# A change to a kernel

A Trainium2 kernel in raw Bass. Each change is traced through the code before it is run; then its result is given, and at the end why.

## The inputs

From the reference program:

~~~python
kernel_name = 'mk_vit_tower_d1_tok_img256_r4_409429'
~~~

The reference program's inputs, by name, type and shape:

~~~text
x: float32 [32, 64, 64, 3]
L0_tok_input_grid: float32 [64, 64, 2]
L0_tok_P_w: float32 [5, 32]
L0_tok_P_b: float32 [32]
L0_tok_spec_wr: float32 [4, 32, 32, 16, 16]
L0_tok_spec_wi: float32 [4, 32, 32, 16, 16]
L0_tok_conv_w: float32 [4, 32, 32, 3, 3]
L0_tok_conv_b: float32 [4, 32]
L0_tok_Q1_w: float32 [32, 32]
L0_tok_Q1_b: float32 [32]
L0_tok_Q2_w: float32 [32, 1]
L0_tok_Q2_b: float32 [1]
L0_attn_W: float32 [64, 64]
L0_ffn_hl_w: float32 [4, 16, 64]
L0_ffn_hl_b: float32 [4, 16]
L0_ffn_wq: float32 [4, 4, 16, 16]
L0_ffn_wk: float32 [4, 16, 16]
L0_ffn_wv: float32 [4, 16, 16]
L0_ffn_gate_w: float32 [4, 4, 64]
L0_ffn_gate_b: float32 [4, 4]
L0_ffn_ln_g: float32 [16]
L0_ffn_ln_b: float32 [16]
L0_ffn_fc1_w: float32 [16, 16]
L0_ffn_fc1_b: float32 [16]
L0_ffn_fc2_w: float32 [16, 16]
L0_ffn_fc2_b: float32 [16]
L0_ffn_fnorm_g: float32 [16]
L0_ffn_fnorm_b: float32 [16]
L0_ffn_fgate_w: float32 [4, 64]
~~~

## The kernel

This version passes the check below. Parts that the changes do not touch are left out, as marked.

~~~python
from contextlib import ExitStack
import numpy as np
import concourse.bass as bass
from concourse import mybir
F32 = mybir.dt.float32
F32R = mybir.dt.float32r
ALU = mybir.AluOpType
ACT = mybir.ActivationFunctionType
AX = mybir.AxisListType
ds = bass.ds
B, H, W = 32, 64, 64
C = 32
NL = 4
MODES = 16
G = 32
PITCH = G + 1
ROW = 2 * PITCH
AREA = PITCH * ROW
PAIRS = B // 2
HALF = G * G // 2
XIN = 20
def dft_constants():
    th = 2 * np.pi / H
    ex = np.zeros((2, 2, G, 2, 2, MODES))
    ey = np.zeros((2, 2, G, 2, 2, MODES, 2))
    iy = np.zeros((4, MODES, 2, 2, 2, 4, 16, 2))
    ix = np.zeros((4, 2, 2, 4, 2, 2, 2, 2, G))
    k, g = np.arange(MODES), np.arange(G)
    for s in range(2):
        a = th * np.outer(2 * g + s, k)
        for r in range(2):
            ex[s, r, :, r, 0] = np.cos(a)
            ex[s, r, :, r, 1] = -np.sin(a)
    for r in range(2):
        a = th * np.outer(2 * g + r, k)
        for b in range(2):
            ey[b, r, :, 0, b, :, 0] = np.cos(a)
            ey[b, r, :, 0, b, :, 1] = -np.sin(a)
            ey[b, r, :, 1, b, :, 0] = np.sin(a)
            ey[b, r, :, 1, b, :, 1] = np.cos(a)
    ih = np.arange(16)
    for q in range(4):
        for il in range(2):
            for r in range(2):
                a = th * np.outer(k, 4 * ih + 2 * il + r)
                iy[q, :, 0, 0, il, q, :, r] = np.cos(a)
                iy[q, :, 1, 0, il, q, :, r] = -np.sin(a)
                iy[q, :, 0, 1, il, q, :, r] = np.sin(a)
                iy[q, :, 1, 1, il, q, :, r] = np.cos(a)
        for kyb in range(4):
            ky = 4 * q + kyb
            w = (1.0 if ky == 0 else 2.0) / (H * W)
            for s in range(2):
                a = th * ky * (2 * g + s)
                for b in range(2):
                    for il in range(2):
                        ix[q, 0, il, kyb, b, s, il, b] = w * np.cos(a)
                        ix[q, 1, il, kyb, b, s, il, b] = -w * np.sin(a)
    parts = [ex.reshape(128, 64), ey.reshape(128, 128), iy.reshape(128, 512), ix.reshape(128, 256)]
    return np.concatenate(parts, axis=1).astype(np.float32)
def build(nc, xin_d, pw_d, pb_d, dft_d, spec_d, conv_d, convb_d, q1w_d, q1b_d, q2w_d, q2b_d, tail_d, onehot_d, causal_d, out_d):
    x_d = nc.dram_tensor("activations", [PAIRS, 128, G * ROW], F32, kind="Internal").ap()
    h_d = nc.dram_tensor("tower_out", [PAIRS, 4, 2 * G * G], F32, kind="Internal").ap()
    build_tower(nc, xin_d, pw_d, pb_d, dft_d, spec_d, conv_d, convb_d, q1w_d, q1b_d, q2w_d, q2b_d, x_d, h_d)
    build_tail(nc, h_d, tail_d, onehot_d, causal_d, out_d)
def build_tower(nc, xin_d, pw_d, pb_d, dft_d, spec_d, conv_d, convb_d, q1w_d, q1b_d, q2w_d, q2b_d, x_d, h_d):
    with ExitStack() as ctx:
        def sb(name, shape, dt=F32):
            return ctx.enter_context(nc.sbuf_tensor(name, shape, dt))
        def sem(name):
            return ctx.enter_context(nc.semaphore(name))
# ... lines 72 to 75 left out
        ix = dft[:, 704:960].rearrange("p (s n) -> p s n", s=2)
        pw = sb("pw", [128, 128])
        pb = sb("pb", [128, 1])
        q1w = sb("q1w", [128, 128])
        q1b = sb("q1b", [128, 1])
        q2w = sb("q2w", [128, 4])
        q2b = sb("q2b", [128, 1])
        conv_bias = sb("conv_bias", [128, NL])
        bias_now = sb("bias_now", [128, 1])
        conv_stage = sb("conv_stage", [128, 4, 128])
        conv_hi = sb("conv_hi", [128, 4, 128], F32R)
        conv_lo = sb("conv_lo", [128, 4, 128], F32R)
        shared = sb("shared", [128, 4 * B * C])
        xin = shared[:].rearrange("p (k m n) -> p k m n", k=2, m=2)
        x_now = sb("x_now", [128, 2, 2 * G, PITCH])
        halo = sb("halo", [128, AREA])
        halo_hi = sb("halo_hi", [128, 2, AREA], F32R)
        halo_lo = sb("halo_lo", [128, 2, AREA], F32R)
        xt = sb("xt", [128, 2 * G, C])
        ft = sb("ft", [128, 2 * MODES, C])
        spec = sb("spec", [128, 4, 2 * MODES, 4, B])
        wspec = sb("wspec", [128, 4 * MODES, 3, C])
        zt = shared[:].rearrange("p (k b o) -> p k b o", k=4, b=B)
        vt = sb("vt", [128, 2, 16, 2, C])
        biased = sb("biased", [128, 2, HALF])
        hbiased = ft[:].rearrange("p a c -> p (a c)").rearrange("p (u n) -> p u n", u=2)
        hid = xt[:].rearrange("p i c -> p (i c)").rearrange("p (u n) -> p u n", u=4)
        h_now = sb("h_now", [128, 2, HALF])
        psum = ctx.enter_context(nc.psum_tensor("psum", [128, 8, HALF], F32))
        acc = [psum[:, 0, :], psum[:, 1, :]]
        vp = psum[:, 2:4, :].rearrange("p a b -> p (a b)")
        fxp = psum[:, 4:6, :]
        ap_ = psum[:, 6, 0:256]
        yp = psum[:, 7, :]
        zp = psum[:, :, :].rearrange("p a b -> p (a b)")
        s_const = sem("s_const")
        s_const2 = sem("s_const2")
        s_zero = sem("s_zero")
        s_past = sem("s_past")
        s_zhalo = sem("s_zhalo")
        s_zxin = sem("s_zxin")
        s_zspec = sem("s_zspec")
        s_xin = [sem("s_xin0"), sem("s_xin1")]
        s_acc = sem("s_acc")
        s_bias = sem("s_bias")
        s_x = sem("s_x")
        s_store = [sem("s_store0"), sem("s_store1")]
        s_raw = sem("s_raw")
        s_hi = sem("s_hi")
        s_lo = sem("s_lo")
        s_xt = sem("s_xt")
        s_fx = sem("s_fx")
        s_ft = sem("s_ft")
        s_fy = sem("s_fy")
        s_spec = sem("s_spec")
        s_w = sem("s_w")
        s_neg = sem("s_neg")
        s_cw = sem("s_cw")
        s_cwhi = sem("s_cwhi")
# ... lines 135 to 146 left out
        parts = [slice(0, AREA // 2), slice(AREA // 2, AREA)]
        def reached(eng, which, n):
            if not (isinstance(n, int) and n <= 0):
                eng.wait_ge(which, n)
        def over_pairs(eng, pair, after=None):
            pair(0, 0, True)
            pair(1, 1, False)
            with eng.Fori(1, PAIRS // 2) as it:
                pair(it * 2, 0, False)
                pair(it * 2 + 1, 1, False)
        def over_layers(eng, layer):
            with eng.Fori(0, NL - 1) as l:
                layer(l, False)
            layer(NL - 1, True)
        @block.sync
        def _(sp):
            for dst, src in ((pw[:], pw_d), (pb[:], pb_d), (dft[:], dft_d)):
                sp.dma_start(dst, src).then_inc(s_const, 16)
            sp.wait_ge(s_zxin, 1)
            def load_pair(p, k):
                for m in range(2):
                    sp.dma_start(xin[0:XIN, k, m:m + 1, :],
                                 xin_d[:, ds(p * 2 + m, 1), :]).then_inc(s_xin[k], 16)
            load_pair(0, 0)
            load_pair(1, 1)
            for dst, src in ((q1w[:], q1w_d), (q1b[:], q1b_d), (q2w[:], q2w_d), (q2b[:], q2b_d),
                             (conv_bias[:], convb_d)):
                sp.dma_start(dst, src).then_inc(s_const2, 16)
            sp.dma_start(wspec[:, :, 1:3, :], spec_d[0]).then_inc(s_w, 16)
            sp.dma_start(conv_stage[:], conv_d[0]).then_inc(s_cw, 16)
            with sp.Fori(1, PAIRS // 2) as it:
                for k in range(2):
                    sp.wait_ge(s_acc, it * 8 + (4 * k - 4))
                    load_pair(it * 2 + k, k)
            def load_halo(p):
                for s in range(2):
                    for r in range(2):
                        n = G * ROW - (s and r)
                        off = r * ROW + s
                        d = (1 - s) * 64 + (1 - r) * 32
                        g = s * 64 + r * 32
                        sp.dma_start(halo[d:d + 32, off:off + n],
                                     x_d[ds(p, 1), g:g + 32, 0:n].rearrange("a p n -> (a p) n")
                                     ).then_inc(s_raw, 16)
            def layer(l, last):
                for k in range(2):
                    sp.wait_ge(s_store[k], (l + 1) * (16 * PAIRS // 2))
                sp.sem_inc(s_past, 1)
                sp.wait_ge(s_acc, (l + 1) * (4 * PAIRS))
                sp.wait_ge(s_zhalo, 1)
                load_halo(0)
                if not last:
                    sp.wait_ge(s_mix, l + 1)
                    sp.dma_start(wspec[:, :, 1:3, :],
                                 spec_d[ds(l + 1, 1)].rearrange("a p n t o -> (a p) n t o")).then_inc(s_w, 16)
                    sp.wait_ge(s_cwlo, l + 1)
                    sp.wait_ge(s_cwhi, l + 1)
                    sp.dma_start(conv_stage[:],
                                 conv_d[ds(l + 1, 1)].rearrange("a p s n -> (a p) s n")).then_inc(s_cw, 16)
                with sp.Fori(1, PAIRS) as p:
                    sp.wait_ge(s_hi, l * B + p * 2)
                    sp.wait_ge(s_lo, l * B + p * 2)
                    load_halo(p)
            over_layers(sp, layer)
        @block.gpsimd
        def _(pool):
            nc.gpsimd.memset(x_now[:, :, :, G:PITCH], 0.0).then_inc(s_zero, 1)
            nc.gpsimd.memset(spec[:, :, 0:MODES], 0.0).then_inc(s_zspec, 1)
            nc.gpsimd.memset(halo[:], 0.0).then_inc(s_zhalo, 1)
            def store_pair(T, p, k):
                pool.wait_ge(s_x, T * 4 + 4)
                pool.dma_start(x_d[ds(p, 1)].rearrange("a p n -> (a p) n"),
                               x_now[:, k].rearrange("p i j -> p (i j)")).then_inc(s_store[k], 16)
            def negate(l):
                pool.wait_ge(s_w, (l + 1) * 16)
                pool.sem_inc(s_past, 1)
                nc.gpsimd.tensor_scalar(wspec[:, :, 0, :], wspec[:, :, 2, :], -1.0, None,
                                        ALU.mult).then_inc(s_neg, 1)
            negate(0)
            with pool.Fori(0, PAIRS // 2) as it:
                for k in range(2):
                    store_pair(it * 2 + k, it * 2 + k, k)
            with pool.Fori(0, NL - 1) as l:
                negate(l + 1)
                with pool.Fori(0, PAIRS // 2) as it:
                    for k in range(2):
                        store_pair(l * PAIRS + (it * 2 + (k + PAIRS)), it * 2 + k, k)
            with pool.Fori(0, PAIRS // 2) as it:
                for k in range(2):
                    pool.wait_ge(s_h, it * 2 + k + 1)
                    for u in range(4):
                        pool.dma_start(h_d[ds(it * 2 + k, 1), :, HALF * u:HALF * u + HALF]
                                       .rearrange("a p n -> (a p) n"),
                                       h_now[32 * u:32 * u + 4, k, :]).then_inc(s_hst[k], 16)
            for k in range(2):
                pool.wait_ge(s_hst[k], PAIRS // 2 * 4 * 16)
                pool.wait_ge(s_store[k], NL * PAIRS // 2 * 16)
        @block.tensor
        def _(pe):
            mm = nc.tensor.matmul
            def rows_forward(T):
                pe.wait_ge(s_xt, T * 2 + 2)
                reached(pe, s_ft, T)
                for m in range(2):
                    for h in range(2):
                        z = mm(fxp[64 * m:64 * m + 64, h, :], ex, xt[:, 32 * h + m:32 * h + 32:2, :],
                               start=True, stop=True)
                z.then_inc(s_fx, 1)
            def columns_forward(T):
                pe.wait_ge(s_ft, T + 1)
                reached(pe, s_spec, T)
                for kyb in range(4):
                    for ri in range(2):
                        for h in range(2):
                            k0 = ri * MODES + 4 * kyb + 2 * h
                            z = mm(ap_[64 * h:64 * h + 64, 64 * kyb:64 * kyb + 64],
                                   ft[:, k0:k0 + 2, :].rearrange("p a c -> p (a c)"), ey[:, ri, :],
                                   start=(ri == 0), stop=(ri == 1))
                z.then_inc(s_fy, 1)
            def project(T, k, first):
                pe.wait_ge(s_xin[k], (T + (2 - k)) * 16)
                for u in range(4):
                    if not (first and u < 2):
                        pe.wait_ge(s_x, T * 4 + (u - 1))
                    mm(acc[u % 2], pw[:], xin[:, k, :, 256 * u:256 * u + 256].rearrange("p m (i j) -> p i m j", j=G),
                       start=True, stop=True).then_inc(s_acc, 1)
                    if u == 1 and not first:
                        rows_forward(T - 1)
                if not first:
                    columns_forward(T - 1)
            pe.wait_ge(s_const, 16 * 3)
            pe.wait_ge(s_zxin, 1)
            over_pairs(pe, project)
            rows_forward(PAIRS - 1)
            columns_forward(PAIRS - 1)
            pe.wait_ge(s_const2, 16 * 5)
            def mix(l):
                pe.wait_ge(s_spec, (l + 1) * PAIRS)
                pe.wait_ge(s_neg, l + 1)
                pe.wait_ge(s_x, (l + 1) * (4 * PAIRS))
                pe.sem_inc(s_past, 1)
                for kx in range(MODES):
                    for im in range(2):
                        col = (2 * kx + im) * 128
                        for ri in range(2):
                            for kyb in range(4):
                                z = mm(zp[32 * kyb:32 * kyb + 32, col:col + 128],
                                       wspec[:, kyb * MODES + kx, 1 + im - ri, :],
                                       spec[:, kyb, 2 * kx + ri].rearrange("p q b -> p (q b)"),
                                       start=(ri == 0), stop=(ri == 1))
                z.then_inc(s_mix, 1)
            def columns_back(l, p):
                for m in range(4):
                    z = mm(vp[:, 256 * m:256 * m + 256], iy[:, m, :],
                           zt[:, :, ds(p * 2, 2), :].rearrange("p k b o -> p k (b o)"), start=True, stop=True)
                z.then_inc(s_v, 1)
            def conv_units(l, p, k, units):
                T = l * PAIRS + p
                for u in units:
                    pe.wait_ge(s_x, T * 4 + (4 * PAIRS + u - 1))
                    if u == 0:
                        pe.wait_ge(s_hi, T * 2 + 2)
                        pe.wait_ge(s_lo, T * 2 + 2)
                    first = True
                    for wts, img in ((conv_hi, halo_hi), (conv_lo, halo_hi), (conv_hi, halo_lo)):
                        grid = img[:, k].rearrange("p (i j) -> p i j", j=PITCH)
                        for t in range(4):
                            di, dj = t // 2, t % 2
                            mm(acc[u % 2], wts[:, t, :], grid[:, 16 * u + 2 * di:16 * u + 2 * di + 16, dj:dj + G],
                               start=first, stop=False, skip_group_check=True)
                            first = False
                    if u == 0:
                        pe.wait_ge(s_vt, T + 1)
                    for ih in range(4):
                        for s in range(2):
                            z = mm(acc[u % 2][64 * s:64 * s + 64, 128 * ih:128 * ih + 128],
                                   vt[:, k, 4 * u + ih].rearrange("p r o -> p (r o)"), ix[:, s, :],
                                   start=False, stop=True, skip_group_check=True)
                    z.then_inc(s_acc, 1)
            def head_hidden(p, k):
                for u in range(4):
                    pe.wait_ge(s_x, p * 4 + (NL * PAIRS * 4 + u + 1))
                    if u >= 2:
                        pe.wait_ge(s_hid, p * 4 + (u - 1))
                    mm(fxp[:, u % 2, :], q1w[:], x_now[:, k, 16 * u:16 * u + 16, 0:G],
                       start=True, stop=True).then_inc(s_h1, 1)
            def head_out(p):
                pe.wait_ge(s_hid, p * 4 + 4)
                reached(pe, s_h, p)
                for u in range(4):
                    z = mm(yp[32 * u:32 * u + 4, :], q2w[:], hid[:, u, :], start=True, stop=True)
                z.then_inc(s_y, 1)
            def layer(l, last):
# ... lines 340 to 342 left out
                pe.wait_ge(s_cwlo, l + 1)
                def pair(p, k, first):
                    columns_back(l, p)
                    conv_units(l, p, k, (0, 1))
                    if last and not first:
                        head_hidden(p - 1, 1 - k)
                    elif not first:
                        rows_forward(l * PAIRS + p + (PAIRS - 1))
                    conv_units(l, p, k, (2, 3))
                    if last and not first:
                        head_out(p - 1)
                    elif not first:
                        columns_forward(l * PAIRS + p + (PAIRS - 1))
                over_pairs(pe, pair)
                if last:
                    head_hidden(PAIRS - 1, 1)
                    head_out(PAIRS - 1)
                else:
                    rows_forward(l * PAIRS + (2 * PAIRS - 1))
                    columns_forward(l * PAIRS + (2 * PAIRS - 1))
            over_layers(pe, layer)
        @block.scalar
        def _(act):
            copy = nc.scalar.activation
            def spectrum(T, b):
                act.wait_ge(s_fy, T + 1)
                for q in range(4):
                    g = slice(32 * q, 32 * q + 32)
                    z = copy(spec[g, :, :, q, ds(b, 2)],
                             ap_[g, :].rearrange("p (k b f) -> p k f b", k=4, b=2), ACT.Identity)
                z.then_inc(s_spec, 1)
            def project(T, k, first):
                for u in range(4):
                    act.wait_ge(s_acc, T * 4 + u + 1)
                    if u == 0 and not (isinstance(T, int) and T < 2):
                        act.wait_ge(s_store[k], (T - k) * 8)
                        act.wait_ge(s_xt, T * 2 - 2)
                    copy(x_now[:, k, 16 * u:16 * u + 16, 0:G],
                         acc[u % 2].rearrange("p (i j) -> p i j", j=G), ACT.Identity,
                         bias=pb[:]).then_inc(s_x, 1)
                if not first:
                    spectrum(T - 1, T * 2 - 2)
            act.wait_ge(s_const, 16 * 3)
            act.wait_ge(s_zero, 1)
            act.wait_ge(s_zspec, 2)
            over_pairs(act, project)
            spectrum(PAIRS - 1, B - 2)
            act.wait_ge(s_const2, 16 * 5)
            def split_hi(T, k, m):
                act.wait_ge(s_raw, (T + 1) * 64)
                act.wait_ge(s_acc, T * 4 + (4 * PAIRS - 4))
                copy(halo_hi[:, k, parts[m]], halo[:, parts[m]], ACT.Identity).then_inc(s_hi, 1)
            def add_bias(T, u):
                act.wait_ge(s_acc, T * 4 + (4 * PAIRS + u + 1))
                copy(biased[:, u % 2, :], acc[u % 2], ACT.Identity, bias=bias_now[:]).then_inc(s_bias, 1)
            def head_bias(p, u):
                act.wait_ge(s_h1, p * 4 + u + 1)
                copy(hbiased[:, u % 2, :], fxp[:, u % 2, :], ACT.Identity, bias=q1b[:]).then_inc(s_h1b, 1)
            def head_read(p, k, early):
                act.wait_ge(s_y, p + 1)
                if not early:
                    act.wait_ge(s_hst[k], (p - k) * 32)
                for u in range(4):
                    z = copy(h_now[32 * u:32 * u + 4, k, :], yp[32 * u:32 * u + 4, :], ACT.Identity,
                             bias=q2b[32 * u:32 * u + 4, :])
                z.then_inc(s_h, 1)
            def layer(l, last):
                act.wait_ge(s_cw, (l + 1) * 16)
                act.wait_ge(s_acc, (l + 1) * (4 * PAIRS))
                copy(conv_hi[:], conv_stage[:], ACT.Identity).then_inc(s_cwhi, 1)
                act.wait_ge(s_cwlo, l + 1)
                split_hi(l * PAIRS, 0, 0)
                split_hi(l * PAIRS, 0, 1)
                def pair(p, k, first, more=True):
                    T = l * PAIRS + p
                    add_bias(T, 0)
                    add_bias(T, 1)
                    if last and not first:
                        for u in range(4):
                            head_bias(p - 1, u)
                    if more:
                        split_hi(T + 1, 1 - k, 0)
                    add_bias(T, 2)
                    add_bias(T, 3)
                    if more:
                        split_hi(T + 1, 1 - k, 1)
                    if last and not first:
                        head_read(p - 1, 1 - k, isinstance(p, int) and p < 3)
                    elif not first:
                        spectrum(T + (PAIRS - 1), p * 2 - 2)
                pair(0, 0, True)
                pair(1, 1, False)
                with act.Fori(1, PAIRS // 2 - 1) as it:
                    pair(it * 2, 0, False)
                    pair(it * 2 + 1, 1, False)
                pair(PAIRS - 2, 0, False)
                pair(PAIRS - 1, 1, False, more=False)
                if last:
                    for u in range(4):
                        head_bias(PAIRS - 1, u)
                    head_read(PAIRS - 1, 1, False)
                else:
                    spectrum(l * PAIRS + (2 * PAIRS - 1), B - 2)
            over_layers(act, layer)
        @block.vector
        def _(dve):
            vec = nc.vector
            vec.memset(shared[:], 0.0).then_inc(s_zxin, 1)
            vec.memset(spec[:, :, MODES:2 * MODES], 0.0).then_inc(s_zspec, 1)
            def turn_x(T, k, h):
                dve.wait_ge(s_x, T * 4 + 2 * h + 2)
                reached(dve, s_fx, T)
                vec.transpose(xt[:, 32 * h:32 * h + 32, :],
                              x_now[:, k, 32 * h:32 * h + 32, 0:G]).then_inc(s_xt, 1)
            def turn_rows(T):
                dve.wait_ge(s_fx, T + 1)
                reached(dve, s_fy, T)
                vec.transpose(ft[:].rearrange("p k c -> p c k"),
                              fxp.rearrange("p a b -> p (a b)").rearrange("p (i c) -> p c i", c=C)
                              ).then_inc(s_ft, 1)
            def project(T, k, first):
                turn_x(T, k, 0)
                if not first:
                    turn_rows(T - 1)
                turn_x(T, k, 1)
            over_pairs(dve, project)
            turn_rows(PAIRS - 1)
            def split_lo(T, k, m):
                dve.wait_ge(s_hi, T * 2 + m + 1)
                dve.wait_ge(s_acc, T * 4 + (4 * PAIRS - 4))
                vec.tensor_tensor(halo_lo[:, k, parts[m]], halo[:, parts[m]], halo_hi[:, k, parts[m]].bitcast(F32),
                                  ALU.subtract).then_inc(s_lo, 1)
            def leaky(out, src, **kw):
                return vec.scalar_tensor_tensor(out=out, in0=src, scalar=0.01, in1=src, op0=ALU.mult, op1=ALU.max)
            def activate(T, l, last, p, k, u):
                dve.wait_ge(s_bias, T * 4 + u + 1)
                if u == 0:
                    early = isinstance(p, int) and p < 2
                    if not last or early:
                        dve.wait_ge(s_store[k], (T + (PAIRS - k)) * 8)
                    else:
                        dve.wait_ge(s_h1, p * 4 - 4)
                leaky(x_now[:, k, 16 * u:16 * u + 16, 0:G],
                      biased[:, u % 2, :].rearrange("p (i j) -> p i j", j=G)).then_inc(s_x, 1)
            def head_activate(p, u):
                dve.wait_ge(s_h1b, p * 4 + u + 1)
                reached(dve, s_y, p)
                leaky(hid[:, u, :], hbiased[:, u % 2, :]).then_inc(s_hid, 1)
            dve.wait_ge(s_const2, 16 * 5)
            def layer(l, last):
                dve.wait_ge(s_cwhi, l + 1)
                vec.tensor_copy(bias_now[:], conv_bias[:, ds(l, 1)])
                vec.tensor_tensor(conv_lo[:], conv_stage[:], conv_hi[:].bitcast(F32),
                                  ALU.subtract).then_inc(s_cwlo, 1)
                split_lo(l * PAIRS, 0, 0)
                split_lo(l * PAIRS, 0, 1)
                dve.wait_ge(s_mix, l + 1)
                dve.wait_ge(s_acc, (l + 1) * (4 * PAIRS))
                for q in range(4):
                    vec.transpose(zt[:, q], zp.rearrange("p (f q b) -> p q b f", q=4, b=B)[:, q]).then_inc(s_zt, 1)
                def pair(p, k, first, more=True):
                    T = l * PAIRS + p
                    dve.wait_ge(s_v, T + 1)
                    dve.wait_ge(s_acc, T * 4 + (4 * PAIRS - 4))
                    vec.transpose(vt[:, k].rearrange("p h r o -> p (h r) o").rearrange("p y o -> p o y"),
                                  vp.rearrange("p (f o) -> p o f", o=C)).then_inc(s_vt, 1)
                    activate(T, l, last, p, k, 0)
                    activate(T, l, last, p, k, 1)
                    if not last:
                        turn_x(T + PAIRS, k, 0)
                        if not first:
                            turn_rows(T + (PAIRS - 1))
                    elif not first:
                        for u in range(4):
                            head_activate(p - 1, u)
                    if more:
                        split_lo(T + 1, 1 - k, 0)
                    activate(T, l, last, p, k, 2)
                    activate(T, l, last, p, k, 3)
                    if more:
                        split_lo(T + 1, 1 - k, 1)
                    if not last:
                        turn_x(T + PAIRS, k, 1)
                pair(0, 0, True)
                pair(1, 1, False)
                with dve.Fori(1, PAIRS // 2 - 1) as it:
                    pair(it * 2, 0, False)
                    pair(it * 2 + 1, 1, False)
                pair(PAIRS - 2, 0, False)
                pair(PAIRS - 1, 1, False, more=False)
                if last:
                    for u in range(4):
# ... lines 535 to 538 left out
NH, NE, D = 4, 4, 16
TOKENS = B * H // 128 * W
NEG = -1e30
TAIL = [("ident", 128), ("w_attn", 128), ("hl", 128), ("hl_b", 1), ("wq", 256), ("wk", 64), ("wvi", 128),
        ("kmask", 4), ("vmask", 4), ("gate", 32), ("gate_b", 16), ("fc1", 128), ("fc1_b", D), ("fc2", 128),
        ("fc2_b", D), ("ln_g", D), ("ln_b", D), ("fnorm_g", D), ("fnorm_b", D), ("fgate", 8), ("fold", 64)]
def build_tail(nc, h_d, tail_d, onehot_d, causal_d, out_d):
    with ExitStack() as ctx:
        def sb(name, shape, dt=F32):
            return ctx.enter_context(nc.sbuf_tensor(name, shape, dt))
        def sem(name):
            return ctx.enter_context(nc.semaphore(name))
# ... lines 551 to 580 left out
        psum = ctx.enter_context(nc.psum_tensor("t_psum", [128, 8, 512], F32))
        bank = lambda a, n=1: psum[:, a:a + n, :].rearrange("p a b -> p (a b)")
        s_load = sem("t_load")
        s_const = sem("t_const")
        s_zero = sem("t_zero")
# ... lines 586 to 621 left out
        s_stored = sem("t_stored")
        def reached(eng, which, n):
            if n > 0:
                eng.wait_ge(which, n)
        block = ctx.enter_context(nc.Block())
        CHUNK = 8
        @block.sync
        def _(sp):
            for b2 in range(2):
                for s in range(2):
                    for r in range(2):
                        rows = slice(64 * b2 + r, 64 * b2 + 64, 2)
                        sp.dma_start(h_in[rows, :, s, :],
                                     h_d[:, 2 * s + r, :].rearrange("b (i m j) -> i b m j", m=2, j=G)[:, :, b2, :]
                                     ).then_inc(s_load, 16)
            sp.dma_start(consts[:], tail_d).then_inc(s_const, 16)
            sp.dma_start(lq[64:128].rearrange("p b e s -> p b (e s)"), onehot_d).then_inc(s_const, 16)
            sp.dma_start(kr[64:128].rearrange("p b n t -> p b (n t)"), causal_d).then_inc(s_const, 16)
            sp.wait_ge(s_out, 1)
            for b2 in range(2):
                sp.dma_start(out_d[b2:B:2].rearrange("b y x -> y b x"),
                             h1[64 * b2:64 * b2 + 64]).then_inc(s_stored, 16)
            sp.wait_ge(s_stored, 32)
        @block.gpsimd
        def _(pool):
            nc.gpsimd.memset(ebd[:], 0.0).then_inc(s_zero, 1)
        @block.tensor
        def _(pe):
            mm = nc.tensor.matmul
            def turn(src, n, free=None):
                pe.wait_ge(s_norm, n)
                if free:
                    pe.wait_ge(*free)
                for k in range(8):
                    t = nc.tensor.transpose(bank(0, 2)[:, 128 * k:128 * k + 128],
                                            src[:, 2 * k:2 * k + 2, :].rearrange("p a b -> p (a b)"), ident)
                t.then_inc(s_turn, 1)
                pe.wait_ge(s_turned, n)
            pe.wait_ge(s_const, 48)
            turn(z, 1)
            for h in range(2):
# ... lines 663 to 681 left out
            for k in range(4):
                mm(bank(2 + k)[0:64, :], c["hl"][:, 64 * (k // 2):64 * (k // 2) + 64],
                   zT[:, 4 * (k % 2):4 * (k % 2) + 4, :], start=True, stop=True).then_inc(s_mm, 1)
            pe.wait_ge(s_mc, 4)
            toks = lambda k: sxT[:, CHUNK * k:CHUNK * k + CHUNK, :]
            for k in range(4):
                for e in range(NE):
# ... lines 689 to 691 left out
                    mm(bank((6 + e) % 8)[0:64, :], c["wq"][0:64, 64 * e:64 * e + 64], toks(k),
                       start=True, stop=True).then_inc(s_mm, 1)
                mm(bank(2 + k)[0:64, :], c["wk"][0:64, :], toks(k), start=True, stop=True).then_inc(s_mm, 1)
            pe.wait_ge(s_vc, 4)
            for k in range(8):
# ... lines 697 to 760 left out
        def _(act):
            copy = nc.scalar.activation
            def root(n, m):
                act.wait_ge(s_var, n)
                copy(small[:, 3, 0:m], small[:, 2, 0:m], ACT.Sqrt).then_inc(s_std, 1)
            def turned(n):
                act.wait_ge(s_turn, n)
                copy(zT[:].rearrange("p a b -> p (a b)"), bank(0, 2), ACT.Identity).then_inc(s_turned, 1)
            act.wait_ge(s_const, 48)
            root(1, 16)
            turned(1)
            act.wait_ge(s_dif, 1)
            act.wait_ge(s_zero, 1)
            for b2 in range(2):
                g = slice(64 * b2, 64 * b2 + 64)
# ... lines 776 to 778 left out
            act.wait_ge(s_tr, 1)
            copy(ebdT[:].rearrange("p a b -> p (a b)"), bank(0, 4), ACT.Identity).then_inc(s_trc, 1)
            root(2, 16)
            turned(2)
# ... lines 783 to 787 left out
            for k in range(4):
                for e in range(NE):
                    act.wait_ge(s_mm, 4 + 5 * k + e + 1)
                    copy(lq[0:64, CHUNK * k:CHUNK * k + CHUNK, e, :],
                         bank((6 + e) % 8)[0:64, :].rearrange("p (b s) -> p b s", s=H),
                         ACT.Identity).then_inc(s_mc, 1)
            for i in range(B + 4):
                if i < B:
                    act.wait_ge(s_df, i + 1)
                    if i >= 2:
                        act.wait_ge(s_pt, i - 1)
                    copy(prob[:, i % 2, :], dif[:, i % 2, :], ACT.Exp, scale=float(D) ** 0.5).then_inc(s_pr, 1)
                if 1 <= i <= B:
                    j = i - 1
                    act.wait_ge(s_pt, j + 1)
                    if j >= 2:
                        act.wait_ge(s_av, j - 1)
                    copy(probT[:, j % 2, :], bank(2 + j % 2), ACT.Identity).then_inc(s_pc, 1)
                if i >= 4:
                    j = i - 4
                    act.wait_ge(s_qt, j + 1)
                    if j >= 2:
                        act.wait_ge(s_g, j - 1)
                    copy(qT[:, j % 2, :], bank(6)[:, 0:128], ACT.Identity).then_inc(s_qc, 1)
            act.wait_ge(s_gd, 1)
            copy(gs[:], gs[:], ACT.Exp).then_inc(s_ge, 1)
            root(3, 64)
            turned(3)
# ... lines 816 to 822 left out
        def _(dve):
            vec = nc.vector
            chain = [0]
            def link(ins):
                chain[0] += 1
                ins.then_inc(s_dve, 1)
                dve.wait_ge(s_dve, chain[0])
            def wide(a, n):
                return a.unsqueeze(2).to_broadcast([128, a.shape[1], n])
            def normalise(src, out, n, m, eps, count, last=True):
                total, mean, var, root, inv = (small[:, k, 0:m] for k in range(5))
                cen = xc[:].rearrange("p a b -> p (a b)").rearrange("p (m n) -> p m n", n=n)
# ... lines 835 to 847 left out
            def link_free(ins):
                link(ins)
# ... lines 850 to 868 left out
            normalise(h1[:], z[:], W, 16, 1e-5, 2)
            dve.wait_ge(s_const, 48)
            for k in range(4):
                dve.wait_ge(s_mm, 4 + 5 * k + 5)
# ... lines 873 to 887 left out
            for i in range(B + 2):
                if i < B:
# ... lines 890 to 894 left out
                    vec.tensor_tensor(dif[:, i % 2, :].rearrange("p (a t) -> p a t", t=H), s4,
                                      wide(small[:, i % 2, 0:8], H), ALU.subtract).then_inc(s_df, 1)
                if i >= 2:
                    j = i - 2
# ... lines 899 to 922 left out
            link(vec.tensor_reduce(gm, g3, AX.X, ALU.max))
            vec.tensor_tensor(g3, g3, wide(gm, NE), ALU.subtract).then_inc(s_gd, 1)
            dve.wait_ge(s_ge, 1)
            link(vec.tensor_reduce(gm, g3, AX.X, ALU.add))
# ... lines 927 to 969 left out
            link(vec.tensor_reduce(fm, lg, AX.X, ALU.max))
            vec.tensor_tensor(fl, lg, wide(fm, NH), ALU.subtract).then_inc(s_fe, 1)
            dve.wait_ge(s_fee, 1)
            link(vec.tensor_reduce(fm, fl, AX.X, ALU.add))
# ... lines 974 to 977 left out
def tail_inputs(t):
    t = {k: np.asarray(v) for k, v in t.items()}
    def diag(w, n, rows=128):
        a, b = w.shape
        out = np.zeros((rows, n * b), np.float32)
        for k in range(n):
            out[a * k:a * k + a, b * k:b * k + b] = w
        return out
    def heads(ws, rows=128):
        a, b = ws[0].shape
        out = np.zeros((rows, len(ws) * b), np.float32)
        for k, w in enumerate(ws):
            out[a * k:a * k + a, b * k:b * k + b] = w
        return out
# ... lines 992 to 1017 left out
    row = lambda a: np.tile(a.reshape(1, -1), (128, 1))
# ... lines 1019 to 1024 left out
    p["fold"] = np.tile(np.eye(64, dtype=np.float32), (2, 1))
    onehot = np.tile(np.eye(64, dtype=np.float32)[:, None, :], (1, B, NE)).reshape(64, B, NE * H)
    causal = np.where(np.tri(H, dtype=bool), 0.0, NEG).astype(np.float32)
    causal = np.tile(causal[:, None, :], (1, B, NH)).reshape(64, B, NH * H)
    return {"tail": np.concatenate([p[n] for n, _ in TAIL], axis=1), "onehot": onehot, "causal": causal}
def tower_inputs(t):
    x = np.ascontiguousarray(t["x"])
    grid = np.ascontiguousarray(t["L0_tok_input_grid"])
    xin = np.empty((2, 2, 5, B, G, G), np.float32)
    xin[:, :, 0:2] = grid.reshape(G, 2, G, 2, 2).transpose(3, 1, 4, 0, 2)[:, :, :, None]
    xin[:, :, 2:5] = x.reshape(B, G, 2, G, 2, 3).transpose(4, 2, 5, 0, 1, 3)
    def per_pixel(w, rows=128):
        n, m = w.shape
        out = np.zeros((rows, 4 * m), np.float32)
        for g in range(4):
            out[n * g:n * g + n, m * g:m * g + m] = w
        return out
    conv_w = np.asarray(t["L0_tok_conv_w"])
    conv = np.zeros((NL, 2, 2, C, 2, 2, 2, 2, C), np.float32)
    for di in range(2):
        for dj in range(2):
            for r1 in range(2):
                for s1 in range(2):
                    for r in range(2):
                        for s in range(2):
                            ky, kx = 2 * di + r1 - r, 2 * dj + s1 - s
                            if 0 <= ky < 3 and 0 <= kx < 3:
                                conv[:, s1, r1, :, di, dj, s, r, :] = conv_w[:, :, :, ky, kx].transpose(0, 2, 1)
    spec = np.stack([np.asarray(t["L0_tok_spec_wr"]), np.asarray(t["L0_tok_spec_wi"])])
    spec = spec.reshape(2, NL, C, C, MODES, 4, 4).transpose(1, 6, 2, 5, 4, 0, 3)
    four = lambda b: np.tile(np.asarray(b).reshape(-1), 4).reshape(128, 1)
    return {
        "xin": xin.reshape(XIN, B, G * G),
        "pw": per_pixel(np.asarray(t["L0_tok_P_w"])),
        "pb": four(t["L0_tok_P_b"]),
        "dft": dft_constants(),
        "spec": np.ascontiguousarray(spec).reshape(NL, 128, 4 * MODES, 2, C),
        "conv": conv.reshape(NL, 128, 4, 128),
        "convb": np.ascontiguousarray(np.tile(np.asarray(t["L0_tok_conv_b"]), (1, 4)).T),
        "q1w": per_pixel(np.asarray(t["L0_tok_Q1_w"])),
        "q1b": four(t["L0_tok_Q1_b"]),
        "q2w": per_pixel(np.asarray(t["L0_tok_Q2_w"])),
        "q2b": np.tile(np.asarray(t["L0_tok_Q2_b"]).reshape(-1), 128).reshape(128, 1),
    }
def kernel(**inputs):
    import concourse.bacc as bacc
    from concourse.bass_utils import run_bass_kernel_spmd
    nc = bacc.Bacc("TRN2", target_bir_lowering=False, num_devices=1)
    laid = {**tower_inputs(inputs), **tail_inputs(inputs)}
    arrays, args = {}, []
    for name, a in laid.items():
        arrays[f"in_{name}"] = np.ascontiguousarray(a)
        args.append(nc.dram_tensor(f"in_{name}", a.shape, mybir.dt.from_np(a.dtype), kind="ExternalInput").ap())
    args.append(nc.dram_tensor("out", (B, H, W), F32, kind="ExternalOutput").ap())
# ... lines 1079 to 1082 left out
~~~

## The check

Each version is built for the chip and then run in the instruction-level simulator with its race detector on. The run must end, and the outputs must be finite and agree with the reference within bounds. A version can fail by a data race, a semaphore race, a deadlock, NaN or inf, wrong values, a read of memory that it has not written, or a refusal by the build. The simulator fills memory that was never written with NaN and refuses most reads of bytes that still belong to an earlier tile.

## Change 1, to the kernel above

~~~diff
--- before.py
+++ after.py
@@ -91,6 +91,8 @@
         halo = sb("halo", [128, AREA])
         halo_hi = sb("halo_hi", [128, 2, AREA], F32R)
         halo_lo = sb("halo_lo", [128, 2, AREA], F32R)
+        xin_part = [halo_hi[:, k, 0:2 * G * G].rearrange("p (m n) -> p m n", m=2) for k in range(2)]
+        pw_part = sb("pw_part", [128, 128], F32R)
         xt = sb("xt", [128, 2 * G, C])
         ft = sb("ft", [128, 2 * MODES, C])
         spec = sb("spec", [128, 4, 2 * MODES, 4, B])
@@ -114,8 +116,11 @@
         s_past = sem("s_past")
         s_zhalo = sem("s_zhalo")
         s_zxin = sem("s_zxin")
-        s_zspec = sem("s_zspec")
+        s_zspec = [sem("s_zspec0"), sem("s_zspec1")]
         s_xin = [sem("s_xin0"), sem("s_xin1")]
+        s_pw = sem("s_pw")
+        s_xhi = sem("s_xhi")
+        s_xlo = sem("s_xlo")
         s_acc = sem("s_acc")
         s_bias = sem("s_bias")
         s_x = sem("s_x")
@@ -162,11 +167,10 @@
         def _(sp):
             for dst, src in ((pw[:], pw_d), (pb[:], pb_d), (dft[:], dft_d)):
                 sp.dma_start(dst, src).then_inc(s_const, 16)
-            sp.wait_ge(s_zxin, 1)
+            sp.wait_ge(s_zxin, 2)
             def load_pair(p, k):
-                for m in range(2):
-                    sp.dma_start(xin[0:XIN, k, m:m + 1, :],
-                                 xin_d[:, ds(p * 2 + m, 1), :]).then_inc(s_xin[k], 16)
+                for g in range(4):
+                    sp.dma_start(xin[32 * g:32 * g + XIN, k], xin_d[:, ds(p * 2, 2), :]).then_inc(s_xin[k], 16)
             load_pair(0, 0)
             load_pair(1, 1)
             for dst, src in ((q1w[:], q1w_d), (q1b[:], q1b_d), (q2w[:], q2w_d), (q2b[:], q2b_d),
@@ -176,7 +180,8 @@
             sp.dma_start(conv_stage[:], conv_d[0]).then_inc(s_cw, 16)
             with sp.Fori(1, PAIRS // 2) as it:
                 for k in range(2):
-                    sp.wait_ge(s_acc, it * 8 + (4 * k - 4))
+                    sp.wait_ge(s_xhi, it * 2 + (k - 1))
+                    sp.wait_ge(s_xlo, it * 2 + (k - 1))
                     load_pair(it * 2 + k, k)
             def load_halo(p):
                 for s in range(2):
@@ -210,8 +215,8 @@
             over_layers(sp, layer)
         @block.gpsimd
         def _(pool):
+            nc.gpsimd.memset(xin[:, 0], 0.0).then_inc(s_zxin, 1)
             nc.gpsimd.memset(x_now[:, :, :, G:PITCH], 0.0).then_inc(s_zero, 1)
-            nc.gpsimd.memset(spec[:, :, 0:MODES], 0.0).then_inc(s_zspec, 1)
             nc.gpsimd.memset(halo[:], 0.0).then_inc(s_zhalo, 1)
             def store_pair(T, p, k):
                 pool.wait_ge(s_x, T * 4 + 4)
@@ -222,10 +227,25 @@
                 pool.sem_inc(s_past, 1)
                 nc.gpsimd.tensor_scalar(wspec[:, :, 0, :], wspec[:, :, 2, :], -1.0, None,
                                         ALU.mult).then_inc(s_neg, 1)
+            def input_lo(p, k):
+                pool.wait_ge(s_xhi, p + 1)
+                reached(pool, s_xlo, p)
+                nc.gpsimd.tensor_tensor(xin_part[k][64:128], xin[64:128, k], xin_part[k][64:128].bitcast(F32),
+                                        ALU.subtract).then_inc(s_xlo, 1)
+            pool.wait_ge(s_zhalo, 1)
+            pool.wait_ge(s_zero, 1)
+            input_lo(0, 0)
+            input_lo(1, 1)
+            pool.wait_ge(s_xlo, 2)
+            nc.gpsimd.memset(spec[:, :, 0:MODES], 0.0).then_inc(s_zspec[0], 1)
+            pool.wait_ge(s_zspec[0], 1)
+            store_pair(0, 0, 0)
+            with pool.Fori(1, PAIRS // 2) as it:
+                for k in range(2):
+                    input_lo(it * 2 + k, k)
+                    store_pair(it * 2 + (k - 1), it * 2 + (k - 1), 1 - k)
+            store_pair(PAIRS - 1, PAIRS - 1, 1)
             negate(0)
-            with pool.Fori(0, PAIRS // 2) as it:
-                for k in range(2):
-                    store_pair(it * 2 + k, it * 2 + k, k)
             with pool.Fori(0, NL - 1) as l:
                 negate(l + 1)
                 with pool.Fori(0, PAIRS // 2) as it:
@@ -264,18 +284,18 @@
                                    start=(ri == 0), stop=(ri == 1))
                 z.then_inc(s_fy, 1)
             def project(T, k, first):
-                pe.wait_ge(s_xin[k], (T + (2 - k)) * 16)
+                pe.wait_ge(s_xlo, T + 1)
                 for u in range(4):
                     if not (first and u < 2):
                         pe.wait_ge(s_x, T * 4 + (u - 1))
-                    mm(acc[u % 2], pw[:], xin[:, k, :, 256 * u:256 * u + 256].rearrange("p m (i j) -> p i m j", j=G),
+                    mm(acc[u % 2], pw_part[:], xin_part[k][:, :, 256 * u:256 * u + 256].rearrange("p m (i j) -> p i m j", j=G),
                        start=True, stop=True).then_inc(s_acc, 1)
                     if u == 1 and not first:
                         rows_forward(T - 1)
                 if not first:
                     columns_forward(T - 1)
             pe.wait_ge(s_const, 16 * 3)
-            pe.wait_ge(s_zxin, 1)
+            pe.wait_ge(s_pw, 2)
             over_pairs(pe, project)
             rows_forward(PAIRS - 1)
             columns_forward(PAIRS - 1)
@@ -371,7 +391,12 @@
                     z = copy(spec[g, :, :, q, ds(b, 2)],
                              ap_[g, :].rearrange("p (k b f) -> p k f b", k=4, b=2), ACT.Identity)
                 z.then_inc(s_spec, 1)
-            def project(T, k, first):
+            def input_hi(p, k, after):
+                act.wait_ge(s_xin[k], (p + (2 - k)) * 32)
+                if after:
+                    act.wait_ge(s_acc, p * 4 - 4)
+                copy(xin_part[k], xin[:, k], ACT.Identity).then_inc(s_xhi, 1)
+            def project(T, k, first, more=True):
                 for u in range(4):
                     act.wait_ge(s_acc, T * 4 + u + 1)
                     if u == 0 and not (isinstance(T, int) and T < 2):
@@ -380,12 +405,25 @@
                     copy(x_now[:, k, 16 * u:16 * u + 16, 0:G],
                          acc[u % 2].rearrange("p (i j) -> p i j", j=G), ACT.Identity,
                          bias=pb[:]).then_inc(s_x, 1)
+                if more:
+                    input_hi(T + 2, k, True)
                 if not first:
                     spectrum(T - 1, T * 2 - 2)
             act.wait_ge(s_const, 16 * 3)
+            copy(pw_part[:], pw[:], ACT.Identity).then_inc(s_pw, 1)
+            act.wait_ge(s_zxin, 2)
+            input_hi(0, 0, False)
+            input_hi(1, 1, False)
             act.wait_ge(s_zero, 1)
-            act.wait_ge(s_zspec, 2)
-            over_pairs(act, project)
+            project(0, 0, True)
+            for z in s_zspec:
+                act.wait_ge(z, 1)
+            project(1, 1, False)
+            with act.Fori(1, PAIRS // 2 - 1) as it:
+                project(it * 2, 0, False)
+                project(it * 2 + 1, 1, False)
+            project(PAIRS - 2, 0, False, more=False)
+            project(PAIRS - 1, 1, False, more=False)
             spectrum(PAIRS - 1, B - 2)
             act.wait_ge(s_const2, 16 * 5)
             def split_hi(T, k, m):
@@ -447,8 +485,7 @@
         @block.vector
         def _(dve):
             vec = nc.vector
-            vec.memset(shared[:], 0.0).then_inc(s_zxin, 1)
-            vec.memset(spec[:, :, MODES:2 * MODES], 0.0).then_inc(s_zspec, 1)
+            vec.memset(xin[:, 1], 0.0).then_inc(s_zxin, 1)
             def turn_x(T, k, h):
                 dve.wait_ge(s_x, T * 4 + 2 * h + 2)
                 reached(dve, s_fx, T)
@@ -465,7 +502,18 @@
                 if not first:
                     turn_rows(T - 1)
                 turn_x(T, k, 1)
-            over_pairs(dve, project)
+            dve.wait_ge(s_const, 16 * 3)
+            dve.wait_ge(s_pw, 1)
+            for g in (32, 96):
+                z = vec.tensor_tensor(pw_part[g:g + 32, :], pw[g:g + 32, :], pw_part[g:g + 32, :].bitcast(F32),
+                                      ALU.subtract)
+            z.then_inc(s_pw, 1)
+            project(0, 0, True)
+            vec.memset(spec[:, :, MODES:2 * MODES], 0.0).then_inc(s_zspec[1], 1)
+            project(1, 1, False)
+            with dve.Fori(1, PAIRS // 2) as it:
+                project(it * 2, 0, False)
+                project(it * 2 + 1, 1, False)
             turn_rows(PAIRS - 1)
             def split_lo(T, k, m):
                 dve.wait_ge(s_hi, T * 2 + m + 1)
@@ -1055,7 +1103,7 @@
     four = lambda b: np.tile(np.asarray(b).reshape(-1), 4).reshape(128, 1)
     return {
         "xin": xin.reshape(XIN, B, G * G),
-        "pw": per_pixel(np.asarray(t["L0_tok_P_w"])),
+        "pw": np.tile(per_pixel(np.asarray(t["L0_tok_P_w"]), 32), (4, 1)),
         "pb": four(t["L0_tok_P_b"]),
         "dft": dft_constants(),
         "spec": np.ascontiguousarray(spec).reshape(NL, 128, 4 * MODES, 2, C),
~~~

### Trace

1. The diff, hunk by hunk.
   - Views `xin_part[k]` over `halo_hi[:, k, 0:2048]`, and a new `pw_part` (128x128 F32R).
   - `s_zspec` becomes two semaphores; `s_pw`, `s_xhi`, `s_xlo` are new.
   - SP waits `s_zxin` 2, loads each pair into four partition groups, and gates reloads on `s_xhi` and `s_xlo`.
   - Pool memsets `xin[:, 0]`, runs `input_lo`, interleaves stores, and moves the lower `spec` memset and `negate(0)`.
   - PE waits `s_xlo` and `s_pw`, and multiplies the F32R views.
   - ACT copies `pw_part`, runs `input_hi`, and unrolls its pair loop.
   - DVE memsets `xin[:, 1]`, subtracts into `pw_part`, and moves the upper `spec` memset.
   - Host `pw` becomes four stacked 32-row blocks.

2. Shapes. `shared` has 4096 elements, so `xin[:, k]` is [128, 2, 1024]. AREA is 33*66 = 2178, and 2*G*G = 2048 fits in it. `xin_part[k]` is [128, 2, 1024] as well. The matmul slice `256u:256u+256` seen as `p i m j` is 8*2*32 = 512 columns, one bank. Each DMA moves [20, 2, 1024] on both sides. `per_pixel(..., 32)` gives [32, 128], which tiled four times fills [128, 128]; rows 20 to 31 of each group are zero.

3. Are all 128 contraction rows defined? The Pool memset covers `xin[:, 0]` and the DVE memset `xin[:, 1]`, which together are the whole of `shared`. SP and ACT both wait `s_zxin` 2, and only both increments together reach 2. The DMAs fill rows 0 to 19 of each group and the others stay zero. `input_hi` copies all 128 partitions, so no unwritten byte reaches PE.

4. Arithmetic. In `xin_part`, rows 0 to 63 hold the rounded x and rows 64 to 127 hold x minus the rounded x. In `pw_part`, groups 0 and 64 hold the rounded w, groups 32 and 96 the remainder. The four groups sum hi*hi, hi*lo, lo*hi and lo*lo, which is the full product. The conv path of the kernel uses three of these four terms with the same format, so precision is no looser here.

5. `pw_part` order. ACT waits `s_const` 48, copies, and increments `s_pw`. DVE waits `s_const` and `s_pw` 1, then subtracts for g = 32 and 96; only the second carries the increment. Could the first still be running when PE passes `s_pw` 2? The PSUM page of the Trainium skill calls the VectorE queue strict FIFO, with engine-attached updates firing at completion; the second operation follows the first in the pipe. DVE's own increment comes after its wait, so the wait for 1 is met by ACT alone. Both inputs of each subtraction start in one quadrant. In place, each element is read at the address it is written to.

6. Load counts. A pair adds 4*16 = 64 to `s_xin[k]`. The wait is `(p + (2 - k)) * 32`: p=0,k=0 gives 64; p=1,k=1 gives 64; p=2 gives 128; p=3 gives 128; p=14 gives 512; p=15 gives 512. Eight pairs per slot give 512. Can two loads of one slot be in flight and mix their increments? Pair 2 is issued after `s_xhi` >= 1, and that increment follows the full 64. The counts cannot mix.

7. Reload over readers. At it=1,k=0 SP waits both semaphores at 1, so the ACT copy and the Pool subtraction of pair 0 have finished reading slot 0. At it=1,k=1 the value is 2, and at it=7,k=1 it is 14, covering pair 13. The dropped `s_acc` gate protected PE reads of `xin`, and PE no longer reads `xin`.

8. `xin_part[k]` reuse. `input_hi(T+2, k, True)` waits `s_acc` at `(T+2)*4-4 = 4T+4`, which means all four matmuls of pair T are complete. Those followed `s_xlo` >= T+1, and Pool had waited `s_xhi` >= T+1. PE therefore gets both the ACT rows and the Pool rows in order. Values for T=0, 6, 13 are 4, 28, 56, filling pairs 2, 8, 15; pairs 14 and 15 pass `more=False`. The total is 16 copies.

9. Does layer 0 collide with these aliases? ACT waits `s_acc` >= 64 before `split_hi(0, 0, ...)` writes `halo_hi[:, 0]`, and every projection matmul is done by then. `split_hi` writes both parts, so no projection data survives into the conv reads. `zt` shares bytes with `xin`; DVE waits `s_mix` 1 and `s_acc` 64, and the 64th matmul follows `s_xlo` 16, hence every copy, subtraction and load.

10. Pool stores. `store_pair(0)` comes first; at it=1 come `input_lo(2)`, `store_pair(1)` in slot 1, `input_lo(3)`, `store_pair(2)` in slot 0. At it=4 the stores are 7 and 8; at it=7 they are 13 and 14, then 15. All 16 are covered with matching slots. Each DMA waits `s_x` 4p+4, and the pad columns are ordered by Pool's own `s_zero` wait.

11. Is there a cycle? ACT project(0) needs `s_acc` 1 to 4, which PE produces after `s_xlo` 1 and `s_pw` 2. Its `input_hi(2)` needs load 2, which needs `s_xhi` 1 and `s_xlo` 1, both already given. Pool's `input_lo(2)` then runs, and `store_pair(1)` needs `s_x` 8 from ACT project(1), which needs only `s_xlo` 2 on PE. ACT project(3) needs `s_store[1]` 16, issued after `input_lo(2)`. In the middle, store T sits behind `input_lo(T+1)`, whose `input_hi` ran in project(T-1), while the store is first needed at project(T+2). At the end, store 15 needs `s_x` 64 and nothing after it. No cycle forms.

12. `spec` zeroing. Pool clears the lower half after `s_xlo` 2; DVE clears the upper half after its project(0), which needs `s_x` 4 only. ACT waits both `s_zspec` entries before project(1), the first call holding `spectrum`. ACT project(0) needs neither, so there is no circular wait. `negate(0)` now follows the stores; `mix(0)` waits `s_neg` 1 and Pool gets there without help from `mix`.

13. Legality and space. Pool's `input_lo` touches only SBUF, partitions 64 to 127, elementwise. Both matmul operands are F32R, written as F32R by ACT, DVE and Pool. The large tower tiles sum to about 206,632 bytes per partition before the change, plus some 50 bytes of small ones; 512 more gives about 207,200 against about 212,800, leaving about 5,600 bytes. Part of the tower declarations and of `kernel` is left out; nothing is assumed of them beyond `dft`, `ex`, `ey`, `iy`.

14. Forecast. No fault was followed to a failure. The riskiest new access is the projection's use of `halo_hi` as a two-slot staging area; it is closed by `act.wait_ge(s_acc, p * 4 - 4)` within the phase and by `act.wait_ge(s_acc, (l + 1) * (4 * PAIRS))` at its end. What risk remains lies in builder rules for a Pool-written F32R operand. The version is expected to pass.

Verdict before the run: it passes the check (chance of passing: 86 in 100).

### Result

The version passed the check.

## Why change 1 passed

A near version failed with a semaphore race:

~~~text
SemaphoreRace: Pool (I-235) waits for semaphore $106 s_zspec >= 1, which can be met by DVE (I-3015) (incremented it to 1) and also by Pool (I-233) (incremented it to 2): on hardware the wait may pass after either.
~~~

From that version to this one:

~~~diff
--- before.py
+++ after.py
@@ -117,5 +117,5 @@
         s_zhalo = sem("s_zhalo")
         s_zxin = sem("s_zxin")
-        s_zspec = sem("s_zspec")
+        s_zspec = [sem("s_zspec0"), sem("s_zspec1")]
         s_xin = [sem("s_xin0"), sem("s_xin1")]
         s_pw = sem("s_pw")
@@ -238,6 +238,6 @@
             input_lo(1, 1)
             pool.wait_ge(s_xlo, 2)
-            nc.gpsimd.memset(spec[:, :, 0:MODES], 0.0).then_inc(s_zspec, 1)
-            pool.wait_ge(s_zspec, 1)
+            nc.gpsimd.memset(spec[:, :, 0:MODES], 0.0).then_inc(s_zspec[0], 1)
+            pool.wait_ge(s_zspec[0], 1)
             store_pair(0, 0, 0)
             with pool.Fori(1, PAIRS // 2) as it:
@@ -417,5 +417,6 @@
             act.wait_ge(s_zero, 1)
             project(0, 0, True)
-            act.wait_ge(s_zspec, 2)
+            for z in s_zspec:
+                act.wait_ge(z, 1)
             project(1, 1, False)
             with act.Fori(1, PAIRS // 2 - 1) as it:
@@ -509,5 +510,5 @@
             z.then_inc(s_pw, 1)
             project(0, 0, True)
-            vec.memset(spec[:, :, MODES:2 * MODES], 0.0).then_inc(s_zspec, 1)
+            vec.memset(spec[:, :, MODES:2 * MODES], 0.0).then_inc(s_zspec[1], 1)
             project(1, 1, False)
             with dve.Fori(1, PAIRS // 2) as it:
~~~

The easiest place to break was the zeroing of `spec`. Two engines clear it: Pool its lower half, DVE its upper half. Pool also waits for its own memset before `store_pair(0, 0, 0)`.

In the near version both memsets incremented the single `s_zspec`, and Pool waited for 1. The message names the pair: DVE's increment brings the semaphore to 1 and Pool's to 2, so the wait "may pass after either". DVE's memset follows its `project(0, 0, True)`, and nothing places it after Pool's wait or after the increment of Pool's memset. ACT's wait for 2 was sound, because only both increments reach 2.

The deciding rule comes from the message: a wait must not be one that different, unordered increments can meet. Here `pool.wait_ge(s_zspec[0], 1)` can be met only by Pool's memset, since DVE increments `s_zspec[1]`. ACT waits for each entry before `project(1, 1, False)`, the first call that reaches `spectrum`.

The kernel before the change shared `s_zspec` too, but its only wait there was ACT's `act.wait_ge(s_zspec, 2)`. The shared `s_zxin` is safe in the same way, as all its waits are for 2. `s_pw` is safe because DVE increments it only after its own wait for 1.

The printed operations straight after the Pool wait do not touch `spec`; whether the near fault harms data on a chip was not run.

The trace in hindsight. The forecast was right. One clause of step 11 is too narrow: project(1) does not need "only `s_xlo` 2 on PE". ACT also waits for both `s_zspec` entries before it, and PE's `rows_forward(0)` inside it waits for `s_xt` 2. Those waits are met once `s_x` 4, `s_pw` 1 and `s_xlo` 2 are reached, so the finding of no cycle stands. Step 12 came nearest to the fault of the near version: it put both `s_zspec` entries ahead of `spectrum`, but it left out `pool.wait_ge(s_zspec[0], 1)` and did not ask which increment could meet it. Step 5 asked exactly that question of `s_pw` and step 3 of `s_zxin`; steps 6 to 8 closed the load counts and buffer reuse.

The recounts hold: 64 to 512 on `s_xin[k]`, 4, 28 and 56 on `s_acc`, 16 copies, and about 207,200 bytes. Step 13's sum takes the width of `dft`, whose declaration is left out, from `dft_constants`. The result settles step 14's doubt about whether the build accepts a Pool-written F32R operand.

To carry over. When a change adds a wait on a semaphore that two engines increment, list every increment that could meet that value: a wait for the full total is sound where a wait for 1 is not, unless the other increment is ordered after the wait or after the increment that the wait counts.
